# Graph attention layer: projections, edge messages, segment sums and layer normalisation

A Trainium2 kernel in raw Bass, and a series of changes to it. Each change is traced through the code, then its result is given.

The kernel runs in stages over node tiles of 128 rows, ten tiles to a lot: a projection into `xt_tab`, `layer0` with head mixing, two normalisations and the q/kv tables, an edge stage that sums messages into `sum_tab`, and an output stage. Every engine runs its own loop inside a block, and all order between engines comes from semaphores. A `Turns` object on each engine holds registers for the round (`now`, `next`) and for tile counts (`tiles`, `tiles_before`), which `step` advances once in each pass. In the edge stage `dve` handles tiles 4 to 7 with `turn.now` and tiles 0 to 3 with `turn.next`, and `qk` has two slots chosen by `k % 2`.

## The inputs

The reference program's inputs, by name, type and shape:

~~~text
x: float32 [6250, 256]
src: int32 [200000]
dst: int32 [200000]
edge_attr_64: float32 [200000, 64]
edge_weight: float32 [200000]
L0_gnn_weight: float32 [256, 256]
L0_gnn_attn_l: float32 [4, 64]
L0_gnn_attn_r: float32 [4, 64]
L1_gnn_ln_g: float32 [256]
L1_gnn_ln_b: float32 [256]
L1_gnn_Wq: float32 [256, 256]
L1_gnn_bq: float32 [256]
L1_gnn_Wk: float32 [256, 256]
L1_gnn_bk: float32 [256]
L1_gnn_Wv: float32 [256, 256]
L1_gnn_bv: float32 [256]
L1_gnn_Wo: float32 [256, 256]
L1_gnn_bo: float32 [256]
L1_gnn_Wdk: float32 [256, 64]
L1_gnn_bdk: float32 [256]
L1_gnn_Wdv: float32 [256, 64]
L1_gnn_bdv: float32 [256]
~~~

## The kernel

This version passes the check below. Parts that the changes do not touch are left out, as marked.

~~~python
import math
from contextlib import ExitStack
import concourse.bass as bass
from concourse import mybir
P = 128
F32 = mybir.dt.float32
F32R = mybir.dt.float32r
BF16 = mybir.dt.bfloat16
I32 = mybir.dt.int32
U32 = mybir.dt.uint32
ALU = mybir.AluOpType
ACT = mybir.ActivationFunctionType
AX = mybir.AxisListType
EPS = 1e-5
SLOPE = 0.01
CUTOFF = 5.0
H = 256
HEADS = 4
DH = H // HEADS
R = 64
LOT = 10
GROUP = 4
BLOCK_TILES = 8
BLOCK = P * BLOCK_TILES
class Turns:
    def __init__(self, eng, name):
        self.eng = eng
        self.now, self.next, self.now16, self.next16 = (
            eng.alloc_register(f"{name}_{x}") for x in ("now", "next", "now16", "next16"))
        self.before, self.after, self.before16 = (eng.alloc_register(f"{name}_{x}") for x in ("before", "after", "before16"))
        for reg, start in ((self.before, 0), (self.now, 1), (self.next, 2), (self.after, 3), (self.before16, 0), (self.now16, 16), (self.next16, 32)):
            eng.reg_mov(reg, start)
        self.tiles, self.tiles_before = (eng.alloc_register(f"{name}_{x}") for x in ("tiles", "tiles_before"))
        self.reached = eng.alloc_register(f"{name}_reached")
        eng.reg_mov(self.tiles, LOT)
        eng.reg_mov(self.tiles_before, 0)
    def tile(self, j):
        return self.eng.snap(self.tiles, min_val=LOT) + (j + 1)
    def tile_before(self, j):
        return self.eng.snap(self.tiles_before, min_val=0) + (j + 1)
    def reach(self, j):
        self.eng.reg_add(self.reached, self.tiles, j + 1)
        return self.reached
    def reach_before(self, j):
        self.eng.reg_add(self.reached, self.tiles_before, j + 1)
        return self.reached
    def step(self):
        self.eng.reg_add(self.tiles, self.tiles, LOT)
        self.eng.reg_add(self.tiles_before, self.tiles_before, LOT)
        for reg, by in ((self.before, 1), (self.now, 1), (self.next, 1), (self.after, 1), (self.before16, 16), (self.now16, 16), (self.next16, 16)):
            self.eng.reg_add(reg, reg, by)
def gnn_kernel(nc, x, src_tiles, dst_tiles, edge_weight_tiles, src_first, dst_first, edge_attr_t,
               weight, attn_l, attn_r, ln_g, ln_b, wqkv_t, bqkv, wo_t, bo, wd_t, bd, out):
    N = x.shape[0]
    E = edge_attr_t.shape[1]
    BLOCKS = -(-E // BLOCK)
    TILES = -(-N // (P * LOT)) * LOT
    NP = TILES * P
    assert NP >= N + P, "a window that starts at the last node stays in the tables"
    LOTS = TILES // LOT
    FULL, REST = N // P, N % P
    TAB = H + 2 * HEADS
    MASKED = BLOCKS * BLOCK - E
    HALF = BLOCK // 2
    xt_tab = nc.dram_tensor("xt_tab", (NP, TAB), F32, kind="Internal").ap()
    q_tab = nc.dram_tensor("q_tab", (NP, H), F32, kind="Internal").ap()
    kv_tab = nc.dram_tensor("kv_tab", (NP, 2 * H), F32, kind="Internal").ap()
    sum_tab = nc.dram_tensor("sum_tab", (NP, H), F32, kind="Internal").ap()
    with ExitStack() as top:
        def keep(name, shape, dt):
            return top.enter_context(nc.sbuf_tensor(name, shape, dt))
# ... lines 72 to 88 left out
        with nc.cleanup_on_exit(), ExitStack() as ctx:
            def sb(name, shape, dt):
                return ctx.enter_context(nc.sbuf_tensor(name, shape, dt))
            def psum(name, shape, dt):
                return ctx.enter_context(nc.psum_tensor(name, shape, dt))
            def sem(name):
                return nc.alloc_semaphore(name=name)
# ... lines 96 to 137 left out
            with nc.Block() as block:
                @block.sync
                def _(sp):
                    xv = x[0:FULL * P, :].rearrange("(i p) c -> p i c", p=P)
                    sp.dma_start(w_ext[:, :, 0:H], weight.rearrange("(k p) n -> p k n", p=P)).then_inc(w_landed, 16)
                    sp.dma_start(attn[:, 0, :], attn_l.rearrange("h d -> (h d)").partition_broadcast(P)).then_inc(w_landed, 16)
                    sp.dma_start(attn[:, 1, :], attn_r.rearrange("h d -> (h d)").partition_broadcast(P)).then_inc(w_landed, 16)
                    turn = Turns(sp, "sp_project")
                    sp.sem_inc(out_free, LOT)
                    def release(j):
                        sp.wait_ge(stored[j], turn.now16)
                        sp.sem_inc(out_free, 1)
                    with sp.Fori(0, LOTS) as lot:
                        for j in range(LOT):
                            reached = turn.reach(j)
                            sp.wait_ge(go, 1)
                            sp.wait_ge(projected_copied, reached)
                            sp.dma_start(xt_tab[bass.ds(lot * (LOT * P) + j * P, P), :], xt_out[:, j, :]).then_inc(stored[j], 16)
                            if j >= 4:
                                release(j - 4)
                        for j in range(LOT - 4, LOT):
                            release(j)
                        turn.step()
                    sp.dma_start(x_sb[:, 0:FULL, :], xv).then_inc(x_landed, 16)
                    sp.wait_ge(pad_zero, 1)
                    sp.dma_start(x_sb[0:REST, FULL, :], x[FULL * P:N, :]).then_inc(x_landed, 16)
                    sp.wait_ge(x_landed, 32)
                @block.gpsimd
                def _(pool):
# ... lines 167 to 173 left out
                    pool.wait_ge(ident_zero, 2)
                    for t in (ident, ident_bf):
                        nc.gpsimd.affine_select(out=t[:], in_=t[:], compare_op=ALU.not_equal, fill=1.0,
                                                base=0, pattern=[[-1, P]], channel_multiplier=1).then_inc(ident_ready, 1)
                    nc.gpsimd.iota(iota_i[:], pattern=[[1, P]], base=0, channel_multiplier=0).then_inc(iota_ready, 1)
                    nc.gpsimd.iota(steps_i[:], pattern=[[P, 64]], base=0, channel_multiplier=0).then_inc(iota_ready, 1)
                    nc.gpsimd.iota(walk[:, 2, :], pattern=[[BLOCK, BLOCKS]], base=0, channel_multiplier=0).then_inc(iota_ready, 1)
                    nc.gpsimd.memset(x_sb[:, FULL:TILES, :], 0.0).then_inc(pad_zero, 1)
                    def load(row, j, rows):
                        reached = turn.reach_before(j)
                        pool.wait_ge(go, 1)
                        pool.wait_ge(turned, reached)
                        pool.dma_start(x_in[0:rows, j, :], x[row, :]).then_inc(landed[j], 16)
                    if LOTS > 2:
                        with pool.Fori(1, LOTS - 1) as lot:
                            for j in range(LOT):
                                load(bass.ds(lot * (LOT * P) + j * P, P), j, P)
                            turn.step()
                    for j in range(LOT):
# ... lines 193 to 197 left out
                    nc.gpsimd.partition_all_reduce(all_ends[:].rearrange("p a b -> p (a b)"), ends[:].rearrange("p a b -> p (a b)"),
                                                   P, bass.bass_isa.ReduceOp.max).then_inc(all_ready, 1)
                @block.scalar
                def _(act):
# ... lines 202 to 226 left out
                    with act.Fori(0, LOTS):
                        for j in range(LOT):
                            act.wait_ge(turned, turn.tile(j))
# ... lines 230 to 237 left out
                def _(pe):
# ... lines 239 to 242 left out
                    def turn_tile(j, lands):
                        if lands:
                            pe.wait_ge(landed[j], turn.now16)
                        wait_slot(pe, turned_copied, j, turn)
                        for k in range(2):
                            last = nc.tensor.transpose(turned_ps[:, j % 2, k * P:(k + 1) * P], x_in[:, j, k * P:(k + 1) * P], ident[:])
                        last.then_inc(turned, 1)
                    def lot_products(lands):
                        turn_tile(0, lands[0])
                        for j in range(LOT):
                            if j + 1 < LOT:
                                turn_tile(j + 1, lands[j + 1])
                            pe.wait_ge(turned_copied, turn.tile(j))
                            wait_slot(pe, projected_copied, j, turn)
                            for k in range(2):
                                last = nc.tensor.matmul(xt_ps[:, j % 2, 0:TAB], x_t[:, j % 2, k * P:(k + 1) * P], w_ext[:, k, :], start=(k == 0), stop=(k == 1))
                            last.then_inc(projected, 1)
                        turn.step()
# ... lines 261 to 271 left out
                def _(dve):
                    count = [0]
                    def then(ins):
                        count[0] += 1
                        ins.then_inc(dve_step, 1)
                        dve.wait_ge(dve_step, count[0])
# ... lines 278 to 308 left out
                    then(nc.vector.tensor_scalar(wrapped[:], wrapped[:], -CUTOFF, None, ALU.add))
                    nc.vector.scalar_tensor_tensor(out=wrapped[:], in0=wrapped[:], scalar=-1.0, in1=wrapped[:], op0=ALU.mult, op1=ALU.max).then_inc(angle_ready, 1)
                    turn = Turns(dve, "dve_project")
                    dve.sem_inc(projected_copied, LOT)
                    with dve.Fori(0, LOTS):
                        for j in range(LOT):
                            dve.wait_ge(projected, turn.tile(j))
                            dve.wait_ge(out_free, turn.tile_before(j))
                            nc.vector.tensor_copy(xt_out[:, j, :], xt_ps[:, j % 2, 0:TAB]).then_inc(projected_copied, 1)
                        turn.step()
# ... lines 319 to 345 left out
def wait_slot(eng, group, j, turn):
    if j >= 2:
        eng.wait_ge(group, turn.tile(j - 2))
    else:
        eng.wait_ge(group, turn.tile_before(LOT - 2 + j))
class Scope:
    def __init__(self, nc, ctx, prefix):
        self.nc, self.ctx, self.prefix = nc, ctx, prefix
    def sb(self, name, shape, dt):
        return self.ctx.enter_context(self.nc.sbuf_tensor(self.prefix + name, shape, dt))
    def psum(self, name, shape, dt):
        return self.ctx.enter_context(self.nc.psum_tensor(self.prefix + name, shape, dt))
    def sem(self, name):
        return self.nc.alloc_semaphore(name=self.prefix + name)
    def sems(self, name, n):
        return [self.sem(f"{name}{j}") for j in range(n)]
def layer0(nc, a):
    x_sb, ident, wqkv, bias_qkv, first_idx = (a[n] for n in ("x_sb", "ident", "wqkv", "bias_qkv", "first_idx"))
    xt_tab, q_tab, kv_tab, TILES, LOTS, TAB = (a[n] for n in ("xt_tab", "q_tab", "kv_tab", "TILES", "LOTS", "TAB"))
    with nc.cleanup_on_exit(), ExitStack() as ctx:
# ... lines 366 to 402 left out
        with nc.Block() as block:
            @block.gpsimd
            def _(pool):
# ... lines 406 to 409 left out
                with pool.Fori(0, LOTS) as lot:
                    pool.wait_ge(scored, turn.now)
                    pool.wait_ge(weighed_ready, turn.tile_before(LOT - 1))
                    nc.gpsimd.tensor_copy(idx[:], first_idx[:, :, bass.ds(lot * LOT, LOT)]).then_inc(idx_ready, 1)
                    pool.wait_ge(go, 1)
                    pool.wait_ge(idx_ready, turn.next)
                    for j in range(LOT):
                        pool.indirect_dma_start(by_src[:, j, :], None, xt_tab,
                                                bass.IndirectOffsetOnAxis(ap=idx[:, 0, j:j + 1], axis=0)).then_inc(src_landed[j], 16)
                        reached = turn.reach_before(j)
                        pool.wait_ge(go, 1)
                        pool.wait_ge(weighed_ready, reached)
                        pool.indirect_dma_start(by_dst[:, j, :], None, xt_tab,
                                                bass.IndirectOffsetOnAxis(ap=idx[:, 1, j:j + 1], axis=0)).then_inc(dst_landed[j], 16)
                    turn.step()
            @block.sync
            def _(sp):
                turn = Turns(sp, "sp_l0")
                sp.sem_inc(out_free, 2 * LOT)
                def release(j):
                    sp.wait_ge(stored[j], turn.now16)
                    sp.wait_ge(stored2[j], turn.now16)
                    sp.sem_inc(out_free, 1)
                with sp.Fori(0, LOTS) as lot:
                    for j in range(LOT):
                        reached = turn.reach(j)
                        sp.wait_ge(go, 1)
                        sp.wait_ge(q_copied, reached)
                        sp.dma_start(q_tab[bass.ds(lot * (LOT * P) + j * P, P), :], q_out[:, j, :]).then_inc(stored[j], 16)
                        reached = turn.reach(j)
                        sp.wait_ge(go, 1)
                        sp.wait_ge(kv_copied, reached)
                        sp.dma_start(kv_tab[bass.ds(lot * (LOT * P) + j * P, P), :], kv_out[:, j, :]).then_inc(stored2[j], 16)
                        if j >= 4:
                            release(j - 4)
                    for j in range(LOT - 4, LOT):
                        release(j)
                    turn.step()
            @block.tensor
            def _(pe):
# ... lines 450 to 453 left out
                with pe.Fori(0, LOTS) as lot:
                    def turn_tile(j):
                        pe.wait_ge(normed_ready, turn.tile(j))
                        wait_slot(pe, turned_copied, j, turn)
                        for k in range(2):
                            last = nc.tensor.transpose(turned_ps[:, j % 2, k * P:(k + 1) * P], normed[:, j, k * P:(k + 1) * P], ident[:])
                        last.then_inc(turned, 1)
                    turn_tile(0)
                    for j in range(LOT):
                        if j + 1 < LOT:
                            turn_tile(j + 1)
                        pe.wait_ge(turned_copied, turn.tile(j))
# ... lines 466 to 477 left out
            def _(act):
# ... lines 479 to 483 left out
                def copy_turned(j):
                    act.wait_ge(turned, turn.tile_before(j))
                    if j >= 2:
                        act.wait_ge(kv_done, turn.tile(j - 2))
                    else:
                        act.wait_ge(kv_done, turn.tile_before(LOT - 2 + j))
                    nc.scalar.copy(normed_t[:, j % 2, :], turned_ps[:, j % 2, 0:H]).then_inc(turned_copied, 1)
                def probabilities():
                    act.wait_ge(centred, turn.next)
                    act.wait_ge(alpha_ready, turn.now)
                    nc.scalar.activation(prob[:], score[:], ACT.Exp).then_inc(exped, 1)
                def root(inverses, scales):
                    act.wait_ge(inverses, turn.next)
                    nc.scalar.activation(rstd[:], inverse[:], ACT.Sqrt).then_inc(scales, 1)
                def first_norm(lot):
                    root(inverse_ready, rstd_ready)
                    act.wait_ge(shift_ready, turn.next)
                    for j in range(LOT):
                        nc.scalar.activation(x_sb[:, bass.ds(lot * LOT + j, 1), :].rearrange("p a c -> p (a c)"), summed[:, j, :], ACT.Identity,
                                             bias=shift[:, j:j + 1], scale=rstd[:, j:j + 1]).then_inc(x1_ready, 1)
                def second_norm(lot):
                    root(inverse2_ready, rstd2_ready)
                    act.wait_ge(shift2_ready, turn.next)
                    for j in range(LOT):
                        reached = turn.reach_before(j)
                        act.wait_ge(go, 1)
                        act.wait_ge(turned, reached)
                        nc.scalar.activation(normed[:, j, :],
                                             x_sb[:, bass.ds(lot * LOT + j, 1), :].rearrange("p a c -> p (a c)"), ACT.Identity,
                                             bias=shift[:, j:j + 1], scale=rstd[:, j:j + 1]).then_inc(normed_ready, 1)
                probabilities()
                first_norm(0)
                second_norm(0)
                turn.step()
                with act.Fori(1, LOTS) as lot:
                    probabilities()
# ... lines 520 to 529 left out
            def _(dve):
# ... lines 531 to 536 left out
                def evacuate(j):
                    dve.wait_ge(q_done, turn.tile_before(j))
                    dve.wait_ge(out_free, turn.tile_before(j))
                    nc.vector.tensor_tensor(q_out[:, j, :], q_ps[:, j % 2, 0:H], bias_qkv[:, 0:H], ALU.add).then_inc(q_copied, 1)
                    dve.wait_ge(kv_done, turn.tile(j))
                    nc.vector.tensor_tensor(kv_out[:, j, :], kv_ps[:, j % 2, :], bias_qkv[:, H:3 * H], ALU.add).then_inc(kv_copied, 1)
                def alphas():
                    for j in range(LOT):
                        dve.wait_ge(src_landed[j], turn.now16)
                        dve.wait_ge(dst_landed[j], turn.now16)
                    nc.vector.tensor_tensor(score[:], by_src[:, :, H:H + HEADS], by_dst[:, :, H + HEADS:], ALU.add).then_inc(scored, 1)
                    dve.wait_ge(scored, turn.next)
                    nc.vector.scalar_tensor_tensor(out=leaky[:], in0=score[:], scalar=SLOPE, in1=score[:], op0=ALU.mult, op1=ALU.max).then_inc(leaked, 1)
                    dve.wait_ge(leaked, turn.next)
                    nc.vector.tensor_reduce(top_score[:], leaky[:], AX.X, ALU.max).then_inc(topped, 1)
                    dve.wait_ge(topped, turn.next)
                    nc.vector.tensor_tensor(score[:], leaky[:], top_score[:].unsqueeze(2).broadcast_to([P, LOT, HEADS]), ALU.subtract).then_inc(centred, 1)
                    dve.wait_ge(exped, turn.next)
                    nc.vector.tensor_reduce(total[:], prob[:], AX.X, ALU.add).then_inc(totalled, 1)
                    dve.wait_ge(totalled, turn.next)
                    nc.vector.reciprocal(top_score[:], total[:]).then_inc(inverted, 1)
                    dve.wait_ge(inverted, turn.next)
                    nc.vector.tensor_tensor(leaky[:], prob[:], top_score[:].unsqueeze(2).broadcast_to([P, LOT, HEADS]), ALU.mult).then_inc(alpha_ready, 1)
                    dve.wait_ge(alpha_ready, turn.next)
                def scale_and_shift(aggregated, added_eps, inverses, scales, shifts):
                    dve.wait_ge(aggregated, turn.next)
                    nc.vector.tensor_scalar(shift[:], mean_var[:, :, 1], EPS, None, ALU.add).then_inc(added_eps, 1)
                    dve.wait_ge(added_eps, turn.next)
                    nc.vector.reciprocal(inverse[:], shift[:]).then_inc(inverses, 1)
                    dve.wait_ge(scales, turn.next)
                    nc.vector.scalar_tensor_tensor(out=shift[:], in0=mean_var[:, :, 0], scalar=-1.0, in1=rstd[:], op0=ALU.mult, op1=ALU.mult).then_inc(shifts, 1)
                def mix(lot, lagged):
                    for i in range(LOT + 4):
                        if i < LOT:
                            nc.vector.tensor_tensor(weighed[:, i % 3, :].rearrange("p (h d) -> p h d", h=HEADS),
                                                    by_dst[:, i, 0:H].rearrange("p (h d) -> p h d", h=HEADS),
                                                    leaky[:, i, :].unsqueeze(2).broadcast_to([P, HEADS, DH]), ALU.mult).then_inc(weighed_ready, 1)
                        if 0 <= i - 1 < LOT:
                            j = i - 1
                            dve.wait_ge(weighed_ready, turn.tile(j))
                            nc.vector.tensor_reduce(mixed[:, j % 3, :], weighed[:, j % 3, :].rearrange("p (h d) -> p d h", h=HEADS), AX.X, ALU.add).then_inc(mixed_ready, 1)
                        if 0 <= i - 2 < LOT:
                            j = i - 2
                            dve.wait_ge(mixed_ready, turn.tile(j))
                            dve.wait_ge(x1_ready, turn.tile_before(j))
                            nc.vector.tensor_tensor(summed[:, j, :].rearrange("p (h d) -> p h d", h=HEADS),
                                                    x_sb[:, bass.ds(lot * LOT + j, 1), :].rearrange("p a (h d) -> p (a h) d", h=HEADS),
                                                    mixed[:, j % 3, :].unsqueeze(1).broadcast_to([P, HEADS, DH]), ALU.add).then_inc(sum_ready, 1)
                        if 0 <= i - 3 < LOT:
                            j = i - 3
                            dve.wait_ge(sum_ready, turn.tile(j))
                            nc.vector.bn_stats(stats[:, j, :], summed[:, j, :]).then_inc(stat_ready, 1)
                        if 0 <= i - 4 < LOT:
                            j = i - 4
                            reached = turn.reach(j)
                            dve.wait_ge(go, 1)
                            dve.wait_ge(stat_ready, reached)
                            last = nc.vector.bn_aggr(mean_var[:, j, :], stats[:, j, :])
                        if lagged and i >= 2 and i % 2 == 0 and i // 2 - 1 < 6:
                            evacuate(i // 2 - 1)
                    last.then_inc(var_ready, 1)
                def front(lot, lagged):
                    alphas()
                    dve.wait_ge(normed_ready, turn.tile_before(LOT - 1))
                    mix(lot, lagged)
                    scale_and_shift(var_ready, padded, inverse_ready, rstd_ready, shift_ready)
                    if lagged:
                        evacuate(6)
                    for i in range(LOT + 1):
                        if i < LOT:
                            reached = turn.reach(i)
                            dve.wait_ge(go, 1)
                            dve.wait_ge(x1_ready, reached)
                            nc.vector.bn_stats(stats[:, i, :], x_sb[:, bass.ds(lot * LOT + i, 1), :].rearrange("p a c -> p (a c)")).then_inc(stat2_ready, 1)
                        if i >= 1:
                            reached = turn.reach(i - 1)
                            dve.wait_ge(go, 1)
                            dve.wait_ge(stat2_ready, reached)
                            last = nc.vector.bn_aggr(mean_var[:, i - 1, :], stats[:, i - 1, :])
                        if lagged and i == 5:
                            evacuate(7)
                    last.then_inc(var2_ready, 1)
                    scale_and_shift(var2_ready, padded2, inverse2_ready, rstd2_ready, shift2_ready)
                    if lagged:
                        evacuate(8)
# ... lines 622 to 628 left out
def edge_stage(nc, a):
# ... lines 630 to 633 left out
    T, G = BLOCK_TILES, GROUP
    HALF = BLOCK // 2
    with nc.cleanup_on_exit(), ExitStack() as ctx:
# ... lines 637 to 680 left out
        def visits(eng, t):
            return eng.value_load(walk[0:1, 0, bass.ds(t, 1)], min_val=1, max_val=-(-N // P))
        def window_row(eng, first, r):
            return nc.s_assert_within(first + r * P, 0, NP - P,
                                      skip_runtime_bounds_check_because="a window starts at or below the largest dst")
        def columns(half):
            return half.rearrange("r (p j) -> r j p", j=G)
        def tiled(half):
            return half.rearrange("r (j p) -> r j p", j=G)
        with nc.Block() as block:
            @block.sync
            def _(sp):
                turn = Turns(sp, "sp_e")
                def load_attr(g, first):
                    sp.wait_ge(go, 1)
                    sp.wait_ge(high_ready[g], turn.now)
                    sp.wait_ge(low_ready[g], turn.now)
                    part = edge_attr_t[:, bass.ds(first + g * HALF, HALF)]
                    sp.dma_start(attr[0:R, g, :], part).then_inc(attr_top[g], 16)
                    sp.dma_start(attr[R:P, g, :], part).then_inc(attr_bottom[g], 16)
                sp.wait_ge(zeroed, 1)
                with sp.Fori(0, BLOCKS) as t:
# ... lines 703 to 705 left out
                    with sp.Fori(0, n) as r:
                        load_attr(0, edge)
                        sp.wait_ge(go, 1)
                        sp.wait_ge(q_high_ready, turn.now)
                        sp.wait_ge(q_low_ready, turn.now)
                        sp.dma_start(q_win[:], q_tab[bass.ds(window_row(sp, node, r), P), :]).then_inc(q_landed, 16)
                        load_attr(1, edge)
                        turn.step()
# ... lines 714 to 721 left out
                def gather(k):
                    pool.indirect_dma_start(kv[:, k, :], None, kv_tab,
                                            bass.IndirectOffsetOnAxis(ap=idx[:, k:k + 1], axis=0)).then_inc(kv_landed[k], 16)
                def add_sums():
                    pool.wait_ge(go, 1)
                    pool.wait_ge(sums_2, turn.next)
                    pool.wait_ge(added, turn.now16)
                    row = nc.s_assert_within(pool.snap(row_before), 0, NP - P,
                                             skip_runtime_bounds_check_because="it is a window's first row")
                    pool.dma_start(sum_tab[bass.ds(row, P), :], sums[:], accum_op=ALU.add).then_inc(added, 16)
# ... lines 732 to 770 left out
                def segment_sum(k):
                    pe.wait_ge(weighed_2[k], turn.next)
                    pe.wait_ge(message_ready[k], turn.now)
                    if k == 0:
                        pe.wait_ge(sums_2, turn.now)
                    nc.tensor.matmul(sum_ps[:], weighed_hot[:, k, :], message[:, k, :], start=(k == 0), stop=(k == T - 1)).then_inc(summed_2[k], 1)
                def turn_hot(g):
                    pe.wait_ge(hot_ready[g], turn.next)
                    pe.wait_ge(hot_t_ready[1 - g], turn.next if g else turn.now)
                    for k in range(g * G, g * G + G):
                        last = nc.tensor.transpose(hot_ps[:, k % G, :], hot[:, k, :], ident_bf[:])
                    last.then_inc(hot_turned[g], 1)
# ... lines 783 to 794 left out
                def gather_q(k):
                    if k == 0:
                        pe.wait_ge(q_high_ready, turn.next)
                        pe.wait_ge(q_low_ready, turn.next)
                    if k % G == 0:
                        pe.wait_ge(hot_t_ready[k // G], turn.next)
                    if k % 2 == 0:
                        pe.wait_ge(qk_ready[k], turn.now)
                        pe.wait_ge(qk_ready[k + 1], turn.now)
                    nc.tensor.matmul(q_ps[:, k, :], hot_t[:, k, :], q_high[:], start=True, stop=False)
                    nc.tensor.matmul(q_ps[:, k, :], hot_t[:, k, :], q_low[:], start=False, stop=True).then_inc(q_done[k], 1)
# ... lines 806 to 821 left out
            def _(act):
# ... lines 823 to 826 left out
                def round_attr(g, landed, used):
                    act.wait_ge(attr_top[g], landed)
                    act.wait_ge(attr_bottom[g], landed)
                    act.wait_ge(gate_done[G * g + G - 1], used)
                    nc.scalar.copy(tiled(high[:, g, :]), columns(attr[:, g, :])).then_inc(high_ready[g], 1)
                def weigh(k):
                    act.wait_ge(attn_2[k // G], turn.next)
                    act.wait_ge(summed_2[k], turn.now)
                    nc.scalar.activation(weighed_hot[:, k, :], hot[:, k, :], ACT.Copy, scale=attn[:, k // G, k % G:k % G + 1]).then_inc(weighed_2[k], 1)
                def tile(k):
                    act.wait_ge(gate_done[k], turn.next)
                    act.wait_ge(kv_used[k], turn.now)
                    nc.scalar.activation(gates[:, k, :], gate_ps[k % 2][:], ACT.Silu).then_inc(gate_ready[k], 1)
                def copy_hot(g):
                    act.wait_ge(hot_turned[g], turn.next)
                    act.wait_ge(q_done[g * G + G - 1], turn.now)
                    nc.scalar.copy(hot_t[:, g * G:(g + 1) * G, :], hot_ps[:]).then_inc(hot_t_ready[g], 1)
                def second_silu():
                    act.wait_ge(dot_ready[1], turn.now)
                    act.wait_ge(attn_2[1], turn.now)
                    nc.scalar.activation(silu_dot[:, 1, :], dot[:, 1, :], ACT.Silu).then_inc(silu_second_2, 1)
                def take_sums():
                    act.wait_ge(summed_2[T - 1], turn.next)
                    act.wait_ge(added, turn.now16)
                    nc.scalar.copy(sums[:], sum_ps[:]).then_inc(sums_2, 1)
# ... lines 852 to 890 left out
            def _(dve):
                turn = Turns(dve, "dve_e")
                for group in ([place_ready, q_low_ready, dot_ready[0]], low_ready, hot_ready, attn_2,
                              qk_ready[:G], message_ready[:G], kv_used[:G]):
                    for s in group:
                        dve.sem_inc(s, 1)
                for t in (hot, silu_dot, cut_now, gates, message, sums, q_ps):
                    last = nc.vector.memset(t[:], 0.0)
                last.then_inc(ready, 1)
                def edges(k):
                    g = k // G
                    done = turn.now if g else turn.next
                    dve.wait_ge(kv_used[(k - 2) % T], turn.next if 2 <= k < G else turn.now)
                    dve.wait_ge(kv_landed[k], turn.now16)
                    dve.wait_ge(q_done[k + 1 - k % 2], done)
                    nc.vector.tensor_tensor(qk[:, k % 2, :], kv[:, k, 0:H], q_ps[:, k, :], ALU.mult).then_inc(qk_ready[k], 1)
                    dve.wait_ge(gate_ready[k], done)
                    dve.wait_ge(summed_2[k], done)
                    nc.vector.tensor_tensor(message[:, k, :], kv[:, k, H:2 * H], gates[:, k, H:2 * H], ALU.mult).then_inc(message_ready[k], 1)
                    dve.wait_ge(qk_ready[k], done)
                    if k % G == 0:
                        dve.wait_ge(silu_second_2 if g else silu_first, turn.now)
                    nc.vector.tensor_tensor_reduce(product[:], qk[:, k % 2, :], gates[:, k, 0:H], 1.0, 0.0,
                                                   ALU.mult, ALU.add, dot[:, g, k % G:k % G + 1]).then_inc(kv_used[k], 1)
                    if k % G == G - 1:
                        dve.wait_ge(kv_used[k], done)
                        dve.sem_inc(dot_ready[g], 1)
                def attend(g):
                    dve.wait_ge(silu_second_2 if g else silu_first, turn.next if g else turn.now)
                    for k in range(G):
                        dve.wait_ge(weighed_2[g * G + k], turn.now)
                    nc.vector.tensor_tensor(attn[:, g, :], silu_dot[:, g, :], cut_now[:, g, :], ALU.mult).then_inc(attn_2[g], 1)
                def one_hot(g):
                    for k in range(g * G, (g + 1) * G):
                        dve.wait_ge(weighed_2[k], turn.next)
                        last = nc.vector.tensor_scalar(hot[:, k, :], iota[:], place[:, k:k + 1], None, ALU.is_equal)
                    last.then_inc(hot_ready[g], 1)
                def low_attr(g, used):
                    dve.wait_ge(high_ready[g], used)
                    dve.wait_ge(gate_done[G * g + G - 1], used_before[0])
                    nc.vector.tensor_tensor(tiled(low[0:R, g, :]), columns(attr[0:R, g, :]), tiled(high[0:R, g, :]), ALU.subtract).then_inc(low_ready[g], 1)
# ... lines 932 to 934 left out
                with dve.Fori(0, BLOCKS) as t:
                    n = visits(dve, t)
                    with dve.Fori(0, n) as r:
                        nc.vector.tensor_scalar(place[:], dst_f[:, bass.ds(t * T, T)], window_f[:, bass.ds(t, 1)],
                                                steps[:, bass.ds(r, 1)], ALU.subtract, ALU.subtract).then_inc(place_ready, 1)
                        for j in range(G):
                            edges(G + j)
# ... lines 942 to 970 left out
def output_stage(nc, a):
    x_sb, ident, wo, bo_rep, sum_tab, out, TILES, LOTS, N = (
        a[n] for n in ("x_sb", "ident", "wo", "bo_rep", "sum_tab", "out", "TILES", "LOTS", "N"))
    with nc.cleanup_on_exit(), ExitStack() as ctx:
# ... lines 975 to 990 left out
            sem(n) for n in ("turned", "turned_copied", "done", "biased", "sum_ready", "stat_ready", "result_ready", "result_free"))
        var_ready, padded, inverse_ready, rstd_ready, shift_ready = (
            sem(n) for n in ("var_ready", "padded", "inverse_ready", "rstd_ready", "shift_ready"))
        with nc.Block() as block:
            @block.sync
            def _(sp):
                turn = Turns(sp, "sp_o")
                with sp.Fori(0, LOTS) as lot:
                    for j in range(LOT):
                        reached = turn.reach_before(j)
                        sp.wait_ge(go, 1)
                        sp.wait_ge(turned, reached)
                        sp.dma_start(sums[:, j, :], sum_tab[bass.ds(lot * (LOT * P) + j * P, P), :]).then_inc(landed[j], 16)
                    turn.step()
            @block.gpsimd
            def _(pool):
                turn = Turns(pool, "pool_o")
                pool.sem_inc(go, 1)
                pool.sem_inc(result_free, 2 * LOT)
                def store(row, j, rows):
                    reached = turn.reach(j)
                    pool.wait_ge(go, 1)
                    pool.wait_ge(result_ready, reached)
                    pool.dma_start(out[row, :], result[0:rows, j, :]).then_inc(stored[j], 16)
                def release(j):
                    pool.wait_ge(stored[j], turn.now16)
                    pool.sem_inc(result_free, 1)
                with pool.Fori(0, LOTS - 1) as lot:
                    for j in range(LOT):
                        store(bass.ds(lot * (LOT * P) + j * P, P), j, P)
# ... lines 1021 to 1034 left out
            def _(pe):
# ... lines 1036 to 1038 left out
                def turn_tile(j):
                    pe.wait_ge(landed[j], turn.now16)
                    wait_slot(pe, turned_copied, j, turn)
                    for k in range(2):
                        last = nc.tensor.transpose(turned_ps[:, j % 2, k * P:(k + 1) * P], sums[:, j, k * P:(k + 1) * P], ident[:])
                    last.then_inc(turned, 1)
                with pe.Fori(0, LOTS):
                    turn_tile(0)
                    for j in range(LOT):
                        if j + 1 < LOT:
                            turn_tile(j + 1)
                        pe.wait_ge(turned_copied, turn.tile(j))
                        wait_slot(pe, biased, j, turn)
                        for k in range(2):
                            last = nc.tensor.matmul(out_ps[:, j % 2, 0:H], sums_t[:, j % 2, k * P:(k + 1) * P], wo[:, k, :],
                                                    start=(k == 0), stop=(k == 1))
                        last.then_inc(done, 1)
                    turn.step()
            @block.scalar
            def _(act):
# ... lines 1059 to 1062 left out
                def copy_turned(j):
                    act.wait_ge(turned, turn.tile(j))
                    wait_slot(act, done, j, turn)
                    nc.scalar.copy(sums_t[:, j % 2, :], turned_ps[:, j % 2, 0:H]).then_inc(turned_copied, 1)
                def root():
                    act.wait_ge(inverse_ready, turn.next)
                    nc.scalar.activation(rstd[:], inverse[:], ACT.Sqrt).then_inc(rstd_ready, 1)
                def norm(j):
                    act.wait_ge(shift_ready, turn.now)
                    act.wait_ge(result_free, turn.tile_before(j))
                    nc.scalar.activation(result[:, j, :], summed[:, j, :], ACT.Identity, bias=shift[:, j:j + 1],
                                         scale=rstd[:, j:j + 1]).then_inc(result_ready, 1)
# ... lines 1075 to 1087 left out
            def _(dve):
# ... lines 1089 to 1093 left out
                with dve.Fori(0, LOTS) as lot:
                    for i in range(LOT + 3):
                        if i < LOT:
                            dve.wait_ge(done, turn.tile(i))
                            dve.wait_ge(result_ready, turn.tile_before(i))
                            nc.vector.tensor_tensor(summed[:, i, :], out_ps[:, i % 2, 0:H], bo_rep[:], ALU.add).then_inc(biased, 1)
                        if 0 <= i - 1 < LOT:
                            j = i - 1
                            dve.wait_ge(biased, turn.tile(j))
                            nc.vector.scalar_tensor_tensor(out=summed[:, j, :], in0=x_sb[:, bass.ds(lot * LOT + j, 1), :].rearrange("p a c -> p (a c)"),
                                                           scalar=2.0, in1=summed[:, j, :], op0=ALU.mult, op1=ALU.add).then_inc(sum_ready, 1)
                        if 0 <= i - 2 < LOT:
                            j = i - 2
                            dve.wait_ge(sum_ready, turn.tile(j))
                            nc.vector.bn_stats(stats[:, j, :], summed[:, j, :]).then_inc(stat_ready, 1)
                        if 0 <= i - 3 < LOT:
                            j = i - 3
                            reached = turn.reach(j)
                            dve.wait_ge(go, 1)
                            dve.wait_ge(stat_ready, reached)
                            last = nc.vector.bn_aggr(mean_var[:, j, :], stats[:, j, :])
                    last.then_inc(var_ready, 1)
                    dve.wait_ge(var_ready, turn.next)
                    nc.vector.tensor_scalar(padded_var[:], mean_var[:, :, 1], EPS, None, ALU.add).then_inc(padded, 1)
                    dve.wait_ge(padded, turn.next)
                    nc.vector.reciprocal(inverse[:], padded_var[:]).then_inc(inverse_ready, 1)
                    dve.wait_ge(rstd_ready, turn.next)
                    nc.vector.scalar_tensor_tensor(out=shift[:], in0=mean_var[:, :, 0], scalar=-1.0, in1=rstd[:],
                                                   op0=ALU.mult, op1=ALU.mult).then_inc(shift_ready, 1)
                    turn.step()
def kernel(x, src, dst, edge_attr_64, edge_weight, L0_gnn_weight, L0_gnn_attn_l, L0_gnn_attn_r, L1_gnn_ln_g, L1_gnn_ln_b,
# ... lines 1125 to 1133 left out
    def by_tile(values):
        values = np.asarray(values)
        whole = values[:(blocks - 1) * BLOCK].reshape(blocks - 1, 2, P, GROUP)
        last = values[n_edges - BLOCK:].reshape(1, 2, P, GROUP)
        return np.ascontiguousarray(np.concatenate([whole, last]).transpose(2, 0, 1, 3).reshape(P, blocks * BLOCK_TILES))
    def first_edges(values):
        return np.ascontiguousarray(np.asarray(values)[:tiles * P].reshape(tiles, P).T)
    def columns(values):
        return np.ascontiguousarray(np.asarray(values).reshape(2, P).T)
    def beside(*weights):
        return np.ascontiguousarray(np.concatenate([np.asarray(w).T for w in weights], axis=1))
    def joined(*biases):
        return np.concatenate([np.asarray(b) for b in biases])
# ... lines 1147 to 1157 left out
    args = {n: nc.dram_tensor(f"{n}_dram", v.shape, mybir.dt.from_np(v.dtype), kind="ExternalInput").ap() for n, v in arrays.items()}
    out = nc.dram_tensor("out_dram", x.shape, F32, kind="ExternalOutput").ap()
# ... lines 1160 to 1163 left out
~~~

## The check

Each version is built for the chip and then run in the instruction-level simulator with its race detector on. The run must end, and the outputs must be finite and agree with the reference within bounds. A version can fail by a data race (a PSUM bank conflict among them), a semaphore race, a deadlock, NaN or inf, wrong values, a read of memory that it has not written, or a refusal by the build. The simulator fills memory that was never written with NaN and refuses most reads of bytes that still belong to an earlier tile.

## Change 1, to the kernel above

~~~diff
--- before.py
+++ after.py
@@ -1100,8 +1100,8 @@
                         if 0 <= i - 1 < LOT:
                             j = i - 1
                             dve.wait_ge(biased, turn.tile(j))
-                            nc.vector.scalar_tensor_tensor(out=summed[:, j, :], in0=x_sb[:, bass.ds(lot * LOT + j, 1), :].rearrange("p a c -> p (a c)"),
-                                                           scalar=2.0, in1=summed[:, j, :], op0=ALU.mult, op1=ALU.add).then_inc(sum_ready, 1)
+                            nc.vector.tensor_tensor(summed[:, j, :], summed[:, j, :],
+                                                    x_sb[:, bass.ds(lot * LOT + j, 1), :].rearrange("p a c -> p (a c)"), ALU.add).then_inc(sum_ready, 1)
                         if 0 <= i - 2 < LOT:
                             j = i - 2
                             dve.wait_ge(sum_ready, turn.tile(j))
~~~

In the output stage the change replaces the `scalar_tensor_tensor` that adds `x_sb` scaled by 2.0 to `summed` with a `tensor_tensor` that adds `x_sb` unscaled. Two things are to be checked: whether `summed` reaches `bn_stats` with `x_sb` carrying the weight the reference gives it, and whether the in-place add on `summed[:, j, :]` stays ordered by `biased` and `sum_ready`.

`summed[:, i, :]` first receives `out_ps` plus `bo_rep`; call that row a, and the row of `x_sb` x. The kernel above agrees with the reference and forms `scalar=2.0` times x plus a. The new line forms a + x, so one whole x is missing. `first_norm` writes `x_sb` with `scale=rstd[:, j:j + 1]` and `bias=shift[:, j:j + 1]`, which makes a row of about unit variance, so the missing term is not small.

`bn_stats`, `bn_aggr` and `norm` then take away a row's mean and divide by its deviation. That cancels a factor common to a and x, but not a change in their ratio. For a row x that is not constant, the rows a + x and a + 2x normalise alike only where a is a constant plus a multiple of x.

The order is sound. `dve.wait_ge(biased, turn.tile(j))` stands behind the first add of tile j, the in-place add reads and writes the same elements, and `bn_stats` waits on `sum_ready` for that tile. The stages are ordered correctly, yet `out` holds the wrong mixture of x and a.

Verdict: it gives wrong values.

Result: the version gave wrong values.

~~~text
output 0 (6250, 256): relative error 2.057e-01 (under 2e-2 is asked for); farthest at (5378, 16): 1.2202937602996826 for -0.2977284789085388
~~~

## Change 2, to the kernel above

~~~diff
--- before.py
+++ after.py
@@ -588,7 +588,7 @@
                             nc.vector.bn_stats(stats[:, j, :], summed[:, j, :]).then_inc(stat_ready, 1)
                         if 0 <= i - 4 < LOT:
                             j = i - 4
-                            reached = turn.reach(j)
+                            reached = turn.tile(j)
                             dve.wait_ge(go, 1)
                             dve.wait_ge(stat_ready, reached)
                             last = nc.vector.bn_aggr(mean_var[:, j, :], stats[:, j, :])
@@ -604,12 +604,10 @@
                         evacuate(6)
                     for i in range(LOT + 1):
                         if i < LOT:
-                            reached = turn.reach(i)
-                            dve.wait_ge(go, 1)
-                            dve.wait_ge(x1_ready, reached)
+                            dve.wait_ge(x1_ready, turn.tile(i))
                             nc.vector.bn_stats(stats[:, i, :], x_sb[:, bass.ds(lot * LOT + i, 1), :].rearrange("p a c -> p (a c)")).then_inc(stat2_ready, 1)
                         if i >= 1:
-                            reached = turn.reach(i - 1)
+                            reached = turn.tile(i - 1)
                             dve.wait_ge(go, 1)
                             dve.wait_ge(stat2_ready, reached)
                             last = nc.vector.bn_aggr(mean_var[:, i - 1, :], stats[:, i - 1, :])
~~~

The change passes `turn.tile` expressions instead of the `reached` register to the `stat_ready`, `stat2_ready` and `x1_ready` waits in `mix` and `front`, and drops the `go` wait before `x1_ready`. Two things are to be checked: whether each `bn_aggr` still waits until its own tile's `stats` are written, and whether the `x1_ready` wait alone orders `bn_stats` behind `first_norm`'s write to `x_sb`.

Each `bn_stats` adds 1 to `stat_ready` or `stat2_ready` for its tile. `turn.tile(j)` is `self.tiles` plus j + 1, the same 10·(lot + 1) + j + 1 that `reach(j)` put in the register. In lot 0 tile 9 asks for 20 when ten calls have been issued, so the counts start ten ahead, and the threshold is met by tile j's own call. The Trainium skill's PSUM page calls VectorE's queue strict FIFO, so the increments come in tile order. In `mix` the `bn_stats` of tile j is issued one value of i earlier, and in `front` likewise, so every `bn_aggr` waits for an instruction already issued and for its own `stats`.

`first_norm` writes a tile of `x_sb` and adds 1 to `x1_ready` on that same activation. In lot 0 `mix` asks `x1_ready` for j + 1 through `turn.tile_before(j)`, before `first_norm` has its `shift`, so this count too starts at ten. `turn.tile(i)` is then reached by tile i of this lot. The `go` wait had the fixed threshold 1 and could not stand for a tile. The `x1_ready` wait alone gives the order.

Verdict: it passes the check.

Result: the version passed the check.

## Change 3, on top of change 2

~~~diff
--- before.py
+++ after.py
@@ -588,7 +588,7 @@
                             nc.vector.bn_stats(stats[:, j, :], summed[:, j, :]).then_inc(stat_ready, 1)
                         if 0 <= i - 4 < LOT:
                             j = i - 4
-                            reached = turn.tile(j)
+                            reached = turn.reach(j)
                             dve.wait_ge(go, 1)
                             dve.wait_ge(stat_ready, reached)
                             last = nc.vector.bn_aggr(mean_var[:, j, :], stats[:, j, :])
@@ -607,7 +607,7 @@
                             dve.wait_ge(x1_ready, turn.tile(i))
                             nc.vector.bn_stats(stats[:, i, :], x_sb[:, bass.ds(lot * LOT + i, 1), :].rearrange("p a c -> p (a c)")).then_inc(stat2_ready, 1)
                         if i >= 1:
-                            reached = turn.tile(i - 1)
+                            reached = turn.reach(i - 1)
                             dve.wait_ge(go, 1)
                             dve.wait_ge(stat2_ready, reached)
                             last = nc.vector.bn_aggr(mean_var[:, i - 1, :], stats[:, i - 1, :])
@@ -898,7 +898,7 @@
                 def edges(k):
                     g = k // G
                     done = turn.now if g else turn.next
-                    dve.wait_ge(kv_used[(k - 2) % T], turn.next if 2 <= k < G else turn.now)
+                    dve.wait_ge(kv_used[(k - 2) % T], turn.now if 2 <= k < G + 2 else done)
                     dve.wait_ge(kv_landed[k], turn.now16)
                     dve.wait_ge(q_done[k + 1 - k % 2], done)
                     nc.vector.tensor_tensor(qk[:, k % 2, :], kv[:, k, 0:H], q_ps[:, k, :], ALU.mult).then_inc(qk_ready[k], 1)
~~~

The change returns two `bn_aggr` waits to `turn.reach` and alters which count `edges` awaits on `kv_used[(k - 2) % T]` for `k` from 0 to 3. Two things are to be checked: whether `kv_used[6]` and `kv_used[7]` can reach `turn.next` before `edges(0)` and `edges(1)` wait for it, and whether `edges(2)` and `edges(3)` overwrite `qk` only after its readers finish.

`kv_used[6]` and `kv_used[7]` get no head start: the setup adds 1 to `kv_used[:G]` only, which is indices 0 to 3. They rise by 1 in each pass of the inner loop, at the `tensor_tensor_reduce` of `edges(6)` and `edges(7)`, which the body calls once through `edges(G + j)`. In the first pass `turn.now` is 1 and `turn.next` is 2. For k = 0 the test `2 <= k < G + 2` is false and `done` is `turn.next`, so `edges(0)` waits until `kv_used[6]` is 2.

After this pass's `edges(6)` it is 1. The second increment belongs to `edges(6)` of the next pass, which `dve` issues only behind this wait. DVE waits for itself, and `edges(1)` asks the same of `kv_used[7]`. Engines that need later DVE counts stop in turn.

For k = 2 and 3 the threshold falls to `turn.now`, 1, which `kv_used[0]` and `kv_used[1]` hold from setup, so this wait no longer stands behind the `qk` readers in `edges(0)` and `edges(1)`. That wait lies behind `edges(0)`, where DVE has already stopped.

Verdict: it deadlocks.

Result: the version deadlocked.

~~~text
DeadlockException: Deadlock detected!
simulate(): machine quiescent with 5 timeline(s) still parked — deadlock:
  Core 0: DVE waits for an instruction of its own.
  The program has branches, so an instruction said to be still to come may never run.
  Core 0: DVE is stuck at I-4633 (EventSemaphore, just before kernel.py:904): e_kv_used6 (Sem174) is 1 and must be >= 2. DVE I-6796 (ISA, kernel.py:911) adds 1 on each pass of its loop, and DVE is stuck in that loop at I-4633; 1 more instruction would add to it.
  Core 0: PE is stuck at I-4231 (EventSemaphore, just before kernel.py:774): e_weighed_24 (Sem186) is 1 and must be >= 2. ACT I-4415 (Activation, kernel.py:833) would add 1, but comes 1 instruction after I-4414, where ACT is stuck; 1 more instruction would add to it.
[cut]
~~~
